# A change to a kernel

A Trainium2 kernel in Tile. Each change is traced through the code before it is run; then its result is given, and at the end why.

## The inputs

From the reference program:

~~~python
kernel_name = 'mk_seq_postln_d1_jaxref_r4_eec7fc'
_drawn_inputs = setup_inputs
def setup_inputs(seed: int=0):
    np.random.seed(seed)
    _w = jnp.asarray
    def _L0_attn_setup():
        import jax, jax.numpy as jnp
        import numpy as np
        B, T, C = (2, 512, 256)
        N_HEAD = 16
        HEAD_DIM = C // N_HEAD
        ATTN_MODE = 'local'
        LOCAL_ATTN_CTX = 64
        def build_mask(n, attn_mode, local_attn_ctx):
            i = jnp.arange(n)[:, None]
            j = jnp.arange(n)[None, :]
            causal = j <= i
            if attn_mode == 'all':
                return causal
            if attn_mode == 'local':
                return causal & (j >= i - local_attn_ctx)
            if attn_mode == 'strided':
                return causal & (j % local_attn_ctx == 0)
            raise ValueError(attn_mode)
        key = jax.random.key(seed)
        k1, k2, k3 = jax.random.split(key, 3)
        s = 0.02
        return {'x': jax.random.normal(k1, (B, T, C), dtype=jnp.float32), 'W_attn': jax.random.normal(k2, (C, 3 * C), dtype=jnp.float32) * s, 'b_attn': jnp.zeros((3 * C,), dtype=jnp.float32), 'W_proj': jax.random.normal(k3, (C, C), dtype=jnp.float32) * s, 'b_proj': jnp.zeros((C,), dtype=jnp.float32)}
    _L0_attn_in = _L0_attn_setup()
    def _L0_ffn_setup():
        import jax, jax.numpy as jnp
        import numpy as np
        LN_EPS = 1e-12
        key = jax.random.key(seed)
        ks = jax.random.split(key, 8)
        B, S, H, I, E = (4, 512, 256, 1024, 8)
        sH = 1.0 / np.sqrt(H)
        sI = 1.0 / np.sqrt(I)
        return {'hidden_states': jax.random.normal(ks[0], (B, S, H), dtype=jnp.float32), 'Wr': jax.random.uniform(ks[1], (E, H), jnp.float32, -sH, sH), 'W1': jax.random.uniform(ks[2], (E, H, I), jnp.float32, -sH, sH), 'b1': jax.random.uniform(ks[3], (E, I), jnp.float32, -sH, sH), 'Wo': jax.random.uniform(ks[4], (I, H), jnp.float32, -sI, sI), 'bo': jax.random.uniform(ks[5], (H,), jnp.float32, -sI, sI), 'gamma': jnp.ones((H,), jnp.float32), 'beta': jnp.zeros((H,), jnp.float32)}
    _L0_ffn_in = _L0_ffn_setup()
    _d = {'L0_attn_x': _L0_attn_in['x'], 'L0_attn_W_attn': _L0_attn_in['W_attn'], 'L0_attn_b_attn': _L0_attn_in['b_attn'], 'L0_attn_W_proj': _L0_attn_in['W_proj'], 'L0_attn_b_proj': _L0_attn_in['b_proj'], 'L0_ffn_Wr': _L0_ffn_in['Wr'], 'L0_ffn_W1': _L0_ffn_in['W1'], 'L0_ffn_b1': _L0_ffn_in['b1'], 'L0_ffn_Wo': _L0_ffn_in['Wo'], 'L0_ffn_bo': _L0_ffn_in['bo'], 'L0_ffn_gamma': _L0_ffn_in['gamma'], 'L0_ffn_beta': _L0_ffn_in['beta']}
    _x0 = _d['L0_attn_x']
    _d['L0_attn_x'] = jax.random.normal(jax.random.fold_in(jax.random.key(seed), 1), (2, 2048, 256), dtype=_x0.dtype)
    del _x0
    return _d
def setup_inputs(seed=0):
    import zlib
    import numpy as np
    out = dict(_drawn_inputs(seed))
    spreads = {'L0_attn_b_attn': (0.0, 0.1),
     'L0_attn_b_proj': (0.0, 0.1),
     'L0_ffn_gamma': (1.0, 0.2),
     'L0_ffn_beta': (0.0, 0.1)}
    factors = {'L0_attn_W_attn': 3.177, 'L0_ffn_b1': 8.0, 'L0_ffn_bo': 5.907}
    for name, (base, spread) in spreads.items():
        noise = np.random.default_rng([zlib.crc32(name.encode()), seed]).standard_normal(out[name].shape)
        drawn = base * np.exp(spread * noise) if base else spread * noise
        out[name] = jnp.asarray(drawn.astype(out[name].dtype))
    for name, factor in factors.items():
        out[name] = (out[name] * factor).astype(out[name].dtype)
    return out
~~~

## The kernel

This version passes the check below. Parts that the changes do not touch are left out, as marked.

~~~python
from contextlib import ExitStack
from functools import partial
import concourse.bass as bass
import concourse.tile as tile
from concourse import mybir
from concourse.bass import ds, ts
from concourse.masks import make_identity
from concourse._compat import with_exitstack
F32 = mybir.dt.float32
BF16 = mybir.dt.bfloat16
I32 = mybir.dt.int32
AF = mybir.ActivationFunctionType
ALU = mybir.AluOpType
AX = mybir.AxisListType
P = 128
CTX = 64
HD = 16
CH = 512
TPC = CH // P
NEG = -1.0e30
GAP = 64
SPLIT = (0, 8, 16, 28, 32)
PIECES = 8
WARM = 16
EARLY = 2
# ... lines 26 to 28 left out
def kernel_body(
    ctx: ExitStack,
# ... lines 31 to 44 left out
):
    nc = tc.nc
    B, T, C = x.shape
    E, _, FF = w1.shape
    KC = C // P
    NH = C // HD
    NT = B * T // P
    TPB = T // P
    NF = FF // P
    NB = (B * T - E) // P + E
    GB = 3
    NA = SPLIT[EARLY] - E + 1
    NFULL = -((E * (P - 1) - B * T) // P)
    ND = NT - NFULL
    NPB = NB - NFULL
    assert C == 256 and NH == 16 and NPB > ND + GB
    xf = x.rearrange("b t c -> (b t) c")
    of = out.rearrange("b t c -> (b t) c")
    const = ctx.enter_context(tc.tile_pool(name="const", bufs=1))
    wpool = ctx.enter_context(tc.tile_pool(name="wpool", bufs=1))
    dram = ctx.enter_context(tc.tile_pool(name="dram", bufs=1, space=bass.MemoryType.DRAM))
    x1_d = dram.tile([B * T, C], F32, name="x1_d")
# ... lines 67 to 77 left out
    fw = ctx.enter_context(tc.tile_pool(name="fw", bufs=1))
    b1_rows = fw.tile([E * NF, P], F32, name="b1_rows")
    b1T = fw.tile([P, E, NF], F32, name="b1T")
    wo_sb = fw.tile([P, NF, C], F32, name="wo_sb")
    bo_bc = fw.tile([P, C], F32, name="bo_bc")
    ga_bc = fw.tile([P, C], F32, name="ga_bc")
    be_bc = fw.tile([P, C], F32, name="be_bc")
    eids, g_idx, s_idx = [], [], []
    for n, name in ((NA, "a"), (NFULL - NA, "b"), (NPB, "c")):
        eids.append(fw.tile([P, n], I32, name=f"eid_{name}"))
    for n, name in ((NA, "a"), (NFULL - NA, "b"), (ND, "c")):
        g_idx.append(fw.tile([P, n], I32, name=f"g_idx_{name}"))
    s_idx = g_idx[0:2] + [fw.tile([P, ND], I32, name="s_idx_c")]
    nblocks = fw.tile([P, 1], I32, name="nblocks")
    begins = fw.tile([P, NPB], I32, name="begins")
    ps_s = ctx.enter_context(tc.tile_pool(name="ps_s", bufs=1, space=bass.MemoryType.PSUM))
    ps_t = ctx.enter_context(tc.tile_pool(name="ps_t", bufs=2, space=bass.MemoryType.PSUM))
    ps_m = ctx.enter_context(tc.tile_pool(name="ps_m", bufs=2, space=bass.MemoryType.PSUM))
    def psum(name):
# ... lines 97 to 103 stand in the diff
    xgs, wbs, bcs, xTs, gTs, phs, pys = {}, {}, {}, {}, {}, {}, {}
    xbos, xbes, experts, picked = {}, {}, {}, {}
    banks_of = {}
    def of_block(tables, b, rows=slice(None)):
        n = 0 if b < NA else 1 if b < NFULL else 2
        at = b - (0, NA, NFULL)[n]
        return tables[n][rows, at : at + 1]
    def gather(b):
        if b < NFULL:
            xg = f6.tile([P, C], F32, tag="xg", name=f"xg_{b}")
        else:
            xg = late["d"].tile([P, C], F32, tag="xd", name=f"xd_{b}")
        nc.gpsimd.indirect_dma_start(
            out=xg,
            out_offset=None,
            in_=x1_d[0 : (SPLIT[EARLY] * P if b < NA else B * T), :],
# ... lines 120 to 122 left out
    def load_weights(b, part=None):
        if part in (None, 0):
# ... lines 125 to 132 left out
        if part is None:
# ... lines 134 to 138 left out
    def residuals(b):
        pool, n = (late["s"], "") if b < NFULL else (late["d"], "d")
        xbos[b] = pool.tile([P, C], F32, tag=f"xbo{n}", name=f"xbo_{b}")
        nc.gpsimd.tensor_tensor(xbos[b], xgs[b], bo_bc, ALU.add)
        xbes[b] = xgs[b] if n else pool.tile([P, C], F32, tag="xbe", name=f"xbe_{b}")
        nc.gpsimd.tensor_tensor(xbes[b], xgs[b], be_bc, ALU.add)
    def turn_in(b):
# ... lines 146 to 149 left out
        if b < NFULL:
            xT = f3.tile([P, KC, P], F32, tag="xgT", name=f"xgT_{b}")
        else:
            xT = late["xT"][:, :, ts(b - NFULL, P)]
        xTs[b] = px, xT
    def keep_in(b):
        px, xT = xTs[b]
        nc.scalar.copy(xT, px[:, 0:C].rearrange("p (k t) -> p k t", k=KC))
    def pick(b):
        at = nc.scalar.value_load(
            begins[0:1, b - NFULL : b - NFULL + 1], min_val=0, max_val=ND * P
        )
        xT = late["x"].tile([P, KC, P], F32, tag="xpT", name=f"xpT_{b}")
        nc.scalar.copy(xT, late["xT"][:, :, ds(at, P)])
        picked[b] = at, xT
    def first_layer(b, units):
        wb, xT = wbs[b], (picked[b][1] if b in picked else xTs[b][1])
        for f in units:
            h = f // (NF // 2)
            if f == 0:
                if b < NFULL:
                    gTs[b] = f2.tile([P, NF, P], F32, tag="gT", name=f"gT_{b}")
                banks_of[b] = 2 * (len(banks_of) % 2)
            if f % (NF // 2) == 0:
                phs[b, h] = ps_s.tile(
                    [P, 4, P], F32, tag=f"s{banks_of[b] + h}", name=f"ph_{b}_{h}"
                )
            for k in range(KC):
                nc.tensor.matmul(
                    phs[b, h][:, f % (NF // 2), :],
                    lhsT=wb[:, k, ts(f, P)], rhs=xT[:, k, :],
                    start=(k == 0), stop=(k == KC - 1),
                )
    def gelus(b, h):
        ph = phs.pop((b, h))
# ... lines 185 to 190 left out
    def second_layer(b):
        gT = gTs.pop(b) if b < NFULL else late["gT"][:, :, ts(b - NFULL, P)]
        py = psum(f"py2_{b}")
        for f in range(NF):
            nc.tensor.matmul(
                py[:, 0:C], lhsT=gT[:, f, :], rhs=wo_sb[:, f, :],
# ... lines 197 to 208 left out
    def finish_block(b, places=s_idx):
        y = late["3"].tile([P, C], F32, tag="y", name=f"y_{b}")
        nc.vector.tensor_tensor(y, pys.pop(b)[:, 0:C], xbos[b], ALU.add)
# ... lines 212 to 219 left out
        res = late["3"].tile([P, C], F32, tag="res", name=f"res_{b}")
        nc.vector.tensor_scalar(res, y, mv[:, 0:1], rs, ALU.subtract, ALU.mult)
        nc.gpsimd.indirect_dma_start(
            out=of[:, :],
            out_offset=bass.IndirectOffsetOnAxis(ap=of_block(places, b), axis=0),
            in_=res,
            in_offset=None,
            bounds_check=B * T - 1,
# ... lines 228 to 230 left out
    with ExitStack() as att:
        aw = att.enter_context(tc.tile_pool(name="aw", bufs=1))
        xp = att.enter_context(tc.tile_pool(name="xp", bufs=2))
        p2 = att.enter_context(tc.tile_pool(name="p2", bufs=2))
        small = att.enter_context(tc.tile_pool(name="small", bufs=4))
        def load_x(c):
            xt = xp.tile([P, TPC, C], F32, tag="xt", name=f"xt_{c}")
            nc.sync.dma_start(
                out=xt, in_=xf[ts(c, CH), :].rearrange("(j p) c -> p j c", p=P)
            )
            return xt
        xts = {0: load_x(0)}
        bst = aw.tile([3 * KC, P], F32, name="bst")
        nc.sync.dma_start(out=bst, in_=b_attn.rearrange("(g p) -> g p", p=P))
        wa = aw.tile([P, KC, 3 * C], F32, name="wa")
        wav = w_attn.rearrange("(k p) f -> p k f", p=P)
        for n in range(3):
            nc.sync.dma_start(out=wa[:, :, ts(n, C)], in_=wav[:, :, ts(n, C)])
        bv_bc = aw.tile([P, C], F32, name="bv_bc")
        nc.sync.dma_start(out=bv_bc, in_=b_attn[2 * C : 3 * C].partition_broadcast(P))
        wrs = aw.tile([E, C], F32, name="wrs")
        nc.sync.dma_start(out=wrs, in_=wr)
        wpj = aw.tile([P, KC, C], F32, name="wpj")
        bp_bc = aw.tile([P, C], F32, name="bp_bc")
# ... lines 255 to 264 left out
        def turn_router():
            pw = psum("pw")
# ... lines 267 to 271 left out
        par_i = aw.tile([P, 1], I32, name="par_i")
        nc.gpsimd.iota(par_i, pattern=[[0, 1]], base=0, channel_multiplier=1)
        nc.vector.tensor_scalar(par_i, par_i, HD, None, ALU.bitwise_and)
        par_f = aw.tile([P, 1], F32, name="par_f")
        nc.vector.tensor_copy(par_f, par_i)
        half = aw.tile([P, 2], F32, name="half")
        unit = HD**-0.5 / HD
        nc.vector.tensor_scalar(half[:, 0:1], par_f, -unit, HD**-0.5, ALU.mult, ALU.add)
        nc.vector.tensor_scalar(half[:, 1:2], par_f, unit, None, ALU.mult)
# ... lines 281 to 288 stand in the diff
            nc.gpsimd.iota(lag_i[part], pattern=[[0, 2], [1, CTX]], base=0, channel_multiplier=-1)
        nc.vector.tensor_copy(row63[:, 0:1], row_i)
        nc.vector.tensor_scalar(row63[:, 0:1], row63[:, 0:1], CTX - 1.0, None, ALU.is_equal)
        nc.vector.tensor_scalar(row63[:, 1:2], row63[:, 0:1], -1.0, 1.0, ALU.mult, ALU.add)
        temps = p2.tile([P, 4, 4, P], F32, tag="pT", name="temps", bufs=1)
        off, lag, one, two = (temps[:, n, 0, :] for n in range(4))
        far = temps[:, 0, 1, :]
        nc.vector.tensor_copy(off, off_i)
        nc.vector.tensor_copy(lag, lag_i.rearrange("p a q -> p (a q)"))
        nc.vector.tensor_scalar(lag, lag, 0.0, row63[:, 0:1], ALU.is_gt, ALU.max)
        m_a = aw.tile([P, P], BF16, name="m_a")
        nc.vector.tensor_scalar(m_a, lag, NEG, None, ALU.mult)
        nc.vector.tensor_scalar(one, off, 0.0, row63[:, 1:2], ALU.is_equal, ALU.mult)
        nc.vector.tensor_scalar(two, off, CTX + 1.0, None, ALU.is_equal)
        nc.vector.tensor_tensor(one, one, two, ALU.subtract)
        nc.vector.tensor_scalar(two, off, 1.5, row63[:, 0:1], ALU.is_gt, ALU.mult)
        nc.vector.tensor_tensor(one, one, two, ALU.add)
        m_b = aw.tile([P, 4, P], BF16, name="m_b")
        nc.vector.tensor_copy(m_b, one.unsqueeze(1).to_broadcast([P, 4, P]))
        m_b = m_b.rearrange("p h c -> p (h c)")
        nc.vector.tensor_scalar(far, off, float(CTX), NEG, ALU.is_gt, ALU.mult)
        nc.vector.tensor_scalar(off, off, 0.0, NEG, ALU.is_lt, ALU.mult)
        nc.vector.tensor_tensor(off, off, far, ALU.add)
        nc.vector.memset(off[low, 0:CTX], NEG)
        m_first = aw.tile([P, 4, P], BF16, name="m_first")
        nc.vector.tensor_copy(m_first, off.unsqueeze(1).to_broadcast([P, 4, P]))
        m_first = m_first.rearrange("p h c -> p (h c)")
        pw = psum("warm")
        for n in range(WARM):
            nc.tensor.transpose(pw[:, 0:P], ident, ident)
        bqkv = aw.tile([P, 3 * KC], F32, name="bqkv")
        pb = psum("pb")
        nc.tensor.transpose(pb[:, 0 : 3 * KC], bst, ident[0 : 3 * KC, 0 : 3 * KC])
        nc.vector.tensor_copy(bqkv, pb[:, 0 : 3 * KC])
        bq1 = aw.tile([P, KC], F32, name="bq1")
# ... lines 324 to 343 stand in the diff
                            lhsT=axT[c][:, k, ts(2 * part + a, P)],
# ... lines 345 to 358 stand in the diff
                ks[c] = p2.tile([P, KC, CTX + CH], F32, tag="k", name=f"k_{c}")
                if first:
                    nc.gpsimd.memset(ks[c][:, :, 0:CTX], 0.0)
                else:
                    nc.gpsimd.tensor_copy(ks[c][:, :, 0:CTX], ks[c - 1][:, :, CH : CH + CTX])
            else:
                vs[c] = p2.tile([P, TPC, NH // 2, 3, HD], F32, tag="v", name=f"v_{c}")
                nc.gpsimd.memset(vs[c][:, :, :, 1, :].rearrange("p j m d -> p (j m) d"), 0.0)
                vh[c] = p2.tile([P, TPC, NH // 2, 3, HD], F32, tag="h", name=f"h_{c}")
                if first:
                    nc.gpsimd.memset(vh[c][0:CTX, 0].rearrange("p m s d -> p (m s d)"), 0.0)
        def keep(c, piece, part):
            pm = pxs.pop((c, piece, part))
            if piece == 0:
                if part == 0:
                    nc.scalar.copy(axT[c][:, part, :], pm)
                else:
                    nc.vector.tensor_copy(axT[c][:, part, :], pm)
            elif piece == 1:
                bias = bqkv[:, part : part + 1]
                if part == 0:
                    nc.scalar.activation(
                        qs[c][:, part, 1, :], pm, AF.Identity,
                        bias=bq1[:, part : part + 1], scale=half[:, 1:2],
                    )
                else:
                    nc.vector.tensor_scalar(
                        qs[c][:, part, 1, :], pm, bias, half[:, 1:2], ALU.add, ALU.mult
                    )
                nc.vector.tensor_scalar(
                    qs[c][:, part, 0, :], pm, bias, half[:, 0:1], ALU.add, ALU.mult
                )
            elif piece == 2:
                f = KC + part
                if part == 0:
                    nc.scalar.activation(
                        ks[c][:, part, CTX : CTX + CH], pm, AF.Identity,
                        bias=bqkv[:, f : f + 1], scale=1.0,
                    )
                else:
                    nc.vector.tensor_scalar(
                        ks[c][:, part, CTX : CTX + CH], pm, bqkv[:, f : f + 1], None, ALU.add
                    )
            else:
                for a in range(2):
                    nc.vector.tensor_tensor(
                        vs[c][:, 2 * part + a, :, 0::2, :],
                        pm[:, ts(a, C)].rearrange("p (m s d) -> p m s d", s=2, d=HD),
# ... lines 407 to 411 left out
                if part == 0 and c % (TPB // TPC) > 0:
                    nc.sync.dma_start(
                        out=h[low, 0].rearrange("p m s d -> p (m s d)"),
                        in_=vs[c - 1][high, TPC - 1].rearrange("p m s d -> p (m s d)"),
                    )
                t0, t1 = 2 * part, 2 * part + 2
                t2 = min(t1 + 1, TPC)
# ... lines 419 to 425 left out
        def scores(i):
            c, j = divmod(i, TPC)
            banks[i] = {}
            for r in range(4):
                sc = ps_s.tile([P, 4, P], F32, tag=f"s{r}", name=f"s_{i}_{r}")
# ... lines 431 to 438 left out
            for g in range(KC):
                for o in range(2):
                    for r in range(4):
                        rows = slice(32 * r, 32 * r + 32)
                        for a in range(2):
                            t0 = j * P + a * CTX
                            nc.tensor.matmul(
                                banks[i][r][a * CTX : (a + 1) * CTX, 2 * g + o, :],
                                lhsT=qs[c][rows, g, o, t0 : t0 + CTX],
# ... lines 448 to 451 left out
        def row_max(i, r):
            if r == 0:
                probs[i] = p2.tile([P, 4, 4, P], F32, tag="pr", name=f"pr_{i}", bufs=3)
                maxes[i] = small.tile([P, 4, 4], F32, tag="nm", name=f"nm_{i}")
            nc.vector.tensor_reduce(maxes[i][:, r, :], banks[i][r], AX.X, ALU.max, negate=True)
# ... lines 457 to 462 left out
        def fold(i, pair):
            pr = probs[i]
            if pair == 0:
                sums[i] = p2.tile([P, NH, P // 2], F32, tag="fd", name=f"fd_{i}")
            fd = sums[i]
            two = slice(2 * pair, 2 * pair + 2)
            nc.gpsimd.tensor_tensor(
                fd[:, 8 * pair : 8 * pair + 8, :],
                pr[:, two, :, 0:CTX].rearrange("p r x c -> p (r x) c"),
                pr[:, two, :, CTX:P].rearrange("p r x c -> p (r x) c"), ALU.add,
            )
            if pair == 1:
                n = P // 4
                while n >= 8:
                    nc.gpsimd.tensor_tensor(
                        fd[:, :, 0:n], fd[:, :, 0:n], fd[:, :, n : 2 * n], ALU.add
                    )
                    n //= 2
# ... lines 481 to 490 stand in the diff
                ri.rearrange("p (r g o) -> p r g o", r=4, g=KC).unsqueeze(4).to_broadcast(
                    [P, 4, KC, 2, HD]
                ),
            )
            rTs[i] = rw
        def turn(i, r):
            if r == 0:
                pTs[i] = p2.tile([P, 4, 4, P], F32, tag="pT", name=f"pT_{i}", bufs=1)
            pt = ps_t.tile([P, 4, P], F32, tag="pt", name=f"pt_{i}_{r}")
# ... lines 500 to 502 left out
        def keep_turned(i, r):
            pt = pts.pop((i, r))
# ... lines 505 to 508 left out
        def weigh(i):
            c, j = divmod(i, TPC)
            pT = pTs.pop(i)
            pa = psum(f"pa_{i}")
            values = [t[c][:, j].rearrange("p m s d -> p m (s d)") for t in (vh, vs)]
            for g in range(KC):
                for a in range(2):
                    for o in range(2):
                        for r in range(4):
                            nc.tensor.matmul(
                                pa[32 * r : 32 * r + 32, g * P + a * CTX : g * P + (a + 1) * CTX],
                                lhsT=values[a][:, 4 * g + r, o * HD : o * HD + 32],
                                rhs=pT[:, r, 2 * g + o, a * CTX : (a + 1) * CTX],
# ... lines 522 to 524 left out
        def keep_weighed(i):
            av = p2.tile([P, KC, P], F32, tag="av", name=f"av_{i}", bufs=3)
            nc.scalar.copy(av.rearrange("p g t -> p (g t)"), pas.pop(i)[:, 0:C])
            avs[i] = av
        def turn_inverse(i):
            pt = ps_t.tile([P, 4, P], F32, tag="pt", name=f"pr1_{i}")
            rw = rTs.pop(i).rearrange("p g r o d -> p g (r o d)")
            for g in range(KC):
                nc.tensor.transpose(pt[:, g, :], rw[:, g, :], ident)
            rTs[i] = pt
        def normalise(i):
            nc.vector.tensor_tensor(avs[i], avs[i], rTs.pop(i)[:, 0:KC, :], ALU.mult)
        def join(i):
            c, j = divmod(i, TPC)
            av = avs.pop(i)
            py = ps_t.tile([P, 4, P], F32, tag="pt", name=f"py_{i}")
            py = py.rearrange("p a b -> p (a b)")
            for k in range(KC):
                nc.tensor.matmul(
                    py[:, 0:C], lhsT=av[:, k, :], rhs=wpj[:, k, :],
                    start=(k == 0), stop=(k == KC - 1),
                )
            s = xbs[c][:, j, :]
            nc.vector.tensor_tensor(s, py[:, 0:C], s, ALU.add)
# ... lines 549 to 552 left out
            norms[i] = mv
        def norm_scale(i):
            mv = norms[i]
            rs = small.tile([P, 1], F32, tag="rs", name=f"rs_{i}")
            nc.gpsimd.tensor_tensor(rs, mv[:, 1:2], eps_block, ALU.add)
            nc.gpsimd.tensor_tensor(rs, rs, minus_half, ALU.pow)
            norms[i] = mv, rs
# ... lines 560 to 566 stand in the diff
            nc.sync.dma_start(out=x1_d[ts(i, P), :], in_=x1)
            x1s[i] = x1
        def turn_x1(i):
            c, j = divmod(i, TPC)
            if j == 0:
                x1Ts[c] = p2.tile([P, TPC, KC, P], F32, tag="x1T", name=f"x1T_{c}", bufs=1)
            pt = ps_t.tile([P, 4, P], F32, tag="pt", name=f"px1_{i}")
            x1 = x1s.pop(i)
            for k in range(KC):
                nc.tensor.transpose(pt[:, k, :], x1[:, ts(k, P)], ident)
            pts[i] = pt
        def keep_x1(i):
            c, j = divmod(i, TPC)
            nc.scalar.copy(x1Ts[c][:, j], pts.pop(i)[:, 0:KC, :])
        def route(c):
            pl = ps_t.tile([P, 4, P], F32, tag="pt", name=f"pl_{c}")
            for k in range(KC):
                for j in range(TPC):
                    nc.tensor.matmul(
# ... lines 586 to 592 stand in the diff
            pl = ps_t.tile([P, 4, P], F32, tag="pt", name=f"pl1_{c}")
            nc.tensor.transpose(pl[:, 0, :], x1Ts.pop(c), ident)
            nc.vector.tensor_copy(
                logits[:, ts(c, TPC), :],
                pl[:, 0, :].rearrange("p (j e) -> p j e", e=32)[:, :, 0:E],
            )
        logits = rt.tile([P, NT, E], F32, name="logits")
        hots, ranks, carry, pads = {}, {}, {}, {}
        lows = rt.tile([P, NT], F32, name="lows")
        highs = rt.tile([P, NT], I32, name="highs")
# ... lines 603 to 609 stand in the diff
            return ti, tf
        def routing_constants():
            e_rank = iota([P, E], [[-1, E]], E, 0, "e_rank")[1]
            e_gap = iota([P, E], [[GAP, E]], 0, 0, "e_gap")[1]
            col = iota([P, P], [[1, P]], 0, 0, "col")
            own = iota([P, 1], [[0, 1]], 0, 1, "own")[1]
            tile1 = iota([P, NT], [[1, NT]], 1, 0, "tile1")[1]
            before = rt.tile([P, P], BF16, name="before")
# ... lines 618 to 622 left out
            ones = rt.tile([P, P], BF16, name="ones")
            nc.gpsimd.memset(ones, 1.0)
            one_e = rt.tile([P, E], F32, name="one_e")
            nc.gpsimd.memset(one_e, 1.0)
            none = rt.tile([P, E], F32, name="none")
            nc.gpsimd.memset(none, 0.0)
            carry[-1] = none
            for n, (t0, t1) in enumerate(lots):
                pads[n] = rt.tile([P, t1 - t0 + 1, E], BF16, name=f"oh_{n}")
                nc.gpsimd.memset(pads[n][:, t1 - t0, :], 0.0)
            return e_rank, col, own, before, ones, one_e, tile1, e_gap
        def hot(n):
# ... lines 635 to 637 left out
            top = rt.tile([P, w], F32, name=f"top_{n}")
            nc.vector.tensor_reduce(top, lg, AX.X, ALU.max)
            yield
            eq = rt.tile([P, w, E], F32, name=f"eq_{n}")
# ... lines 642 to 649 left out
            first = rt.tile([P, w], F32, name=f"first_{n}")
            nc.vector.tensor_reduce(first, eq, AX.X, ALU.max)
            yield
            oh = pads[n]
            nc.vector.tensor_tensor(
                oh[:, 0:w, :], eq, first.unsqueeze(2).to_broadcast([P, w, E]), ALU.is_equal
            )
            hots[n] = oh, first
# ... lines 658 to 674 left out
        def places(n):
# ... lines 676 to 678 left out
            pos = rt.tile([P, w + 1, E], F32, name=f"pos_{n}")
            nc.vector.tensor_tensor(
                pos, ranks.pop(n), carry[n - 1].unsqueeze(1).to_broadcast([P, w + 1, E]),
# ... lines 682 to 685 left out
            sel = rt.tile([P, w, E], F32, name=f"sel_{n}")
            nc.vector.tensor_tensor(sel, pos[:, 0:w, :], oh[:, 0:w, :], ALU.mult)
            yield
            r = rt.tile([P, w], F32, name=f"r_{n}")
            nc.vector.tensor_reduce(r, sel, AX.X, ALU.add)
            yield
            spot = rt.tile([P, w], I32, name=f"spot_{n}")
            nc.vector.tensor_copy(spot, r)
            yield
            low = rt.tile([P, w], I32, name=f"low_{n}")
# ... lines 696 to 701 left out
        def one_hots(engine, t):
            col = consts[1][1]
            pool = rt if t < SPLIT[EARLY] else late["r"]
# ... lines 705 to 707 left out
        def late_one_hots(engine, t0, t1):
# ... lines 709 to 713 left out
        def listed(n, ends):
            b = (NA, NFULL - NA, NPB)[n]
            col = consts[1][1]
            done = (late["r"] if n else rt).tile([P, b, E], F32, name=f"done_{n}")
# ... lines 718 to 724 left out
            ef = rt.tile([P, b], F32, name=f"ef_{n}")
# ... lines 726 to 731 left out
            label = rt.tile([P, b], F32, name=f"label_{n}")
# ... lines 733 to 737 left out
        def marked(n, label, base):
# ... lines 739 to 741 left out
            at = rt.tile([P, w], F32, name=f"at_{n}")
# ... lines 743 to 758 left out
        def marks_of(n, label, at):
# ... lines 760 to 762 left out
            for t in range(0, w, 16):
                some = slice(t, t + 16)
# ... lines 765 to 780 left out
        def table(n):
# ... lines 782 to 793 left out
            if n == 2:
                nc.vector.tensor_copy(s_idx[2], g_idx[2])
                some = slice(ND - GB, ND)
                nc.vector.tensor_scalar(s_idx[2][:, some], g_idx[2][:, some], beyond, None, ALU.add)
        def counted(n, cnt, more):
            whole = rt.tile([P, E], I32, name=f"whole_{n}")
            nc.vector.tensor_scalar(whole, cnt, more, None, ALU.add)
            yield
            nc.vector.tensor_scalar(whole, whole, 7, None, ALU.logical_shift_right)
            yield
            nblk = rt.tile([P, E], F32, name=f"nblk_{n}")
            nc.vector.tensor_copy(nblk, whole)
            yield
            return nblk
        taken = rt.tile([P, E], F32, name="taken")
        def first_blocks():
            one_e = consts[5]
            full = yield from counted(0, carry[EARLY - 1], 0.0)
            ends = rt.tile([P, E], F32, name="ends_0")
# ... lines 813 to 815 left out
            base = rt.tile([P, E], F32, name="base_0")
# ... lines 817 to 823 left out
        def other_blocks():
# ... lines 825 to 828 left out
            ends = rt.tile([P, E], F32, name="ends_1")
# ... lines 830 to 832 left out
            first = rt.tile([P, E], F32, name="first_of")
            nc.vector.tensor_tensor(first, ends, left, ALU.subtract)
            yield
            base = rt.tile([P, E], F32, name="base_1")
            nc.vector.tensor_tensor(base, first, taken, ALU.subtract)
            yield
            yield from marked(1, label, base)
            nc.vector.tensor_scalar(first, first, -1.0, float(NFULL - NA), ALU.mult, ALU.add)
            yield
            nc.vector.scalar_tensor_tensor(first, first, 0.0, left, ALU.max, ALU.min)
            yield
            nc.vector.tensor_tensor(taken, taken, first, ALU.add)
            yield
        beyond = rt.tile([P, 1], F32, name="beyond")
        def rest_blocks():
            one_e, e_gap, col = consts[5], consts[7], consts[1][1]
            cnt = carry[len(lots) - 1]
            names = ("ends_2", "count", "stop", "begin", "base_2")
            ends, count, stop, begin, base = [rt.tile([P, E], F32, name=k) for k in names]
# ... lines 852 to 856 left out
            nc.vector.tensor_scalar(nblocks, ends[:, E - 1 : E], float(NFULL), None, ALU.add)
            yield
            nc.vector.tensor_scalar(
                beyond, ends[:, E - 1 : E], float(NPB - GB), float(2 * B * T),
# ... lines 861 to 863 left out
            nc.vector.scalar_tensor_tensor(count, taken, -float(P), cnt, ALU.mult, ALU.add)
            yield
            nc.vector.tensor_tensor_scan(stop, one_e, count, 0.0, ALU.mult, ALU.add)
            yield
            nc.vector.tensor_tensor(begin, stop, count, ALU.subtract)
# ... lines 869 to 872 left out
            nc.vector.scalar_tensor_tensor(base, base, -float(P), begin, ALU.mult, ALU.add)
# ... lines 874 to 894 left out
            full, place, rank = [rt.tile([P, NT], F32, name=k) for k in ("full", "place", "rk")]
            yield from of_expert(full, taken, 2)
            yield from of_expert(place, begin, 3)
# ... lines 898 to 905 left out
            spot = rt.tile([P, 2, NT], I32, name="late_spot")
# ... lines 907 to 913 left out
            late_lows.append(full)
# ... lines 915 to 920 left out
            n = E * NF
            nc.tensor.transpose(pb1[:, 0, 0:n], b1_rows, ident[0:n, 0:n])
            nc.vector.tensor_copy(b1T.rearrange("p e f -> p (e f)"), pb1[:, 0, 0:n])
        ET = mybir.EngineType
        order = ctx.enter_context(ExitStack())
        order.enter_context(
# ... lines 927 to 937 stand in the diff
                project(0, n, part)
                keep(0, n, part)
            if n == 0:
                load_rest()
        def quick_sums(i, r):
            if r == 0:
# ... lines 944 to 958 stand in the diff
        def rest(task):
            for _ in running[task]:
                pass
        for n in range(len(lots)):
# ... lines 963 to 995 stand in the diff
            row_max(t, 0)
            if i == 0:
                consts = routing_constants()
                for r in range(1, 4):
                    row_max(t, r)
                for r in range(2):
# ... lines 1002 to 1014 stand in the diff
                    fold(t, pair)
                continue
            if i == 3:
                turn_router()
            if u is not None:
# ... lines 1020 to 1036 stand in the diff
                task()
            if u is not None:
                turn(u, 2)
# ... lines 1040 to 1049 stand in the diff
            if w is not None:
                turn_inverse(w)
                normalise(w)
            if t == NT - 1:
# ... lines 1054 to 1062 stand in the diff
            if t < NT - 1:
                fold(t, 1)
            if u is not None:
                keep_weighed(u)
            if z is not None:
                turn_x1(z)
                keep_x1(z)
            if i == TPC:
                load_experts()
            if i == 2 * TPC:
                turn_biases()
            if i >= TPC + 3 and (i - 3) % TPC == 0:
                turn_logits((i - 3) // TPC - 1)
            for task in plan.get(i, ()):
                task()
            if t == NT - 1:
# ... lines 1079 to 1088 stand in the diff
        lot = len(lots) - 2
        tiles = list(range(*lots[lot]))
        norm_scale(z)
        for n in range(4 * (NT - 27), 3 * PIECES):
            load_weights(n // PIECES, n % PIECES)
        turn_in(0)
        keep_in(0)
# ... lines 1096 to 1109 left out
        norm(z)
        join(w)
        norm_scale(w)
# ... lines 1113 to 1124 left out
        rest(("hot", lot))
        rank(lot)
        norm(w)
        some(("places", lot), 1)
# ... lines 1129 to 1131 left out
        norm_scale(u)
# ... lines 1133 to 1137 left out
        norm(u)
        rest(("places", lot))
# ... lines 1140 to 1142 left out
        route(NT // TPC - 1)
# ... lines 1144 to 1148 left out
        turn_logits(NT // TPC - 1)
        second_layer(0)
    late["s"] = ctx.enter_context(tc.tile_pool(name="fls", bufs=4))
    late["r"] = ctx.enter_context(tc.tile_pool(name="flr", bufs=1))
    late["3"] = ctx.enter_context(tc.tile_pool(name="fl3", bufs=3))
    late["d"] = ctx.enter_context(tc.tile_pool(name="fld", bufs=ND))
    late["x"] = ctx.enter_context(tc.tile_pool(name="flx", bufs=3))
    late["xT"] = late["r"].tile([P, KC, (ND + 1) * P], F32, name="late_xT")
    late["gT"] = late["r"].tile([P, NF, (ND + 1) * P], F32, name="late_gT")
# ... lines 1158 to 1167 stand in the diff
        if at < len(line):
            load_weights(line[at])
    def block(b):
        last = finish_block(b - 1)
        next(last)
        for task in beside.get((b, 0), ()):
            task()
        if b + 3 < NFULL:
            gather(b + 3)
        if b + 1 < NFULL:
# ... lines 1178 to 1180 left out
        next(last)
        next(last)
        next(last)
        for task in beside.get((b, 1), ()):
            task()
        if b + 1 < NFULL:
# ... lines 1187 to 1189 left out
        if b + 2 < NFULL:
            turn_in(b + 2)
            keep_in(b + 2)
        for n in firsts[b]:
            if n >= NFULL:
# ... lines 1195 to 1198 left out
        n = b - begin + 1 + NFULL
        if NFULL <= n < NFULL + ND:
# ... lines 1201 to 1203 left out
        for m in firsts.get(b + 1, ()):
            if m >= NFULL:
                pick(m)
        next(last)
        for task in beside.get((b, 2), ()):
            task()
        if begin - 2 <= b < begin - 2 + ND:
            gather(b - begin + 2 + NFULL)
        second_layer(b)
    lot = len(lots) - 1
    beside = {
        (1, 0): [partial(rest, ("hot", lot))],
        (1, 2): [partial(rank, lot)] + [partial(one_hots, nc.gpsimd, t) for t in tiles[:4:2]],
        (2, 0): [partial(rest, ("places", lot))],
        (2, 1): [partial(one_hots, nc.vector, t) for t in range(*lots[lot], 2)]
        + [partial(some, "others", 3)],
        (2, 2): [partial(one_hots, nc.gpsimd, t) for t in tiles[4:8:2]],
        (3, 0): [partial(some, "others", 6)],
        (3, 1): [partial(some, "others", 9)],
        (3, 2): [partial(one_hots, nc.gpsimd, t) for t in tiles[8::2]],
# ... lines 1224 to 1240 stand in the diff
        )
    beside[8, 2] = [partial(nc.gpsimd.memset, late["xT"][:, :, ND * P :], 0.0)]
    def close(blocks, places):
        last = iter(())
        for b in blocks:
            if b not in pys:
                second_layer(b)
            this = finish_block(b, places)
            next(this)
            next(this)
            next(last, None)
            next(this)
            next(this)
            last = this
        next(last)
# ... lines 1256 to 1258 left out
    for b in range(1, NFULL):
        block(b)
    close(range(NFULL - 1, NT), s_idx)
    order.close()
    needed = nc.values_load(nblocks[0:1, 0:1], min_val=0, max_val=NB)
    with tc.If(needed > main):
        with tc.manual_schedule(engines={ET.PE, ET.DVE, ET.Activation, ET.Pool, ET.SP}):
            for b in range(main, NB):
                load_weights(b)
                pick(b)
            for b in range(main, NB):
# ... lines 1270 to 1272 left out
            close(range(NT - GB, NT), g_idx)
# ... lines 1274 to 1278 left out
def kernel(**inputs):
# ... lines 1280 to 1286 left out
    for name in _INS:
        a = _np.ascontiguousarray(inputs[name])
        arrays[f"in_{name}_dram"] = a
        args.append(nc.dram_tensor(f"in_{name}_dram", a.shape, _mybir.dt.from_np(a.dtype), kind="ExternalInput").ap())
    for i, (shape, dtype) in enumerate(_OUTS):
        dt = _mybir.dt.from_np(_np.dtype(dtype))
        args.append(nc.dram_tensor(f"out_{i}_dram", shape, dt, kind="ExternalOutput").ap())
# ... lines 1294 to 1298 left out
~~~

## The check

Each version is built for the chip and then run in the instruction-level simulator with its race detector on. The run must end, and the outputs must be finite and agree with the reference within bounds. A version can fail by a data race, a semaphore race, a deadlock, NaN or inf, wrong values, a read of memory that it has not written, or a refusal by the build. The simulator fills memory that was never written with NaN and refuses most reads of bytes that still belong to an earlier tile. Tile gives a tile its slot at its first write; tiles of one tag take their slots in the order in which the code first writes them, while other ready work may be reordered; a deadlock over slots is found when the kernel is built.

## Change 1, to the kernel above

~~~diff
--- before.py
+++ after.py
@@ -97,7 +97,7 @@
         return ps_m.tile([P, 512], F32, tag="pm", name=name)
     f2 = ctx.enter_context(tc.tile_pool(name="f2", bufs=2))
     f3 = ctx.enter_context(tc.tile_pool(name="f3", bufs=3))
-    f6 = ctx.enter_context(tc.tile_pool(name="f6", bufs=5))
+    f6 = ctx.enter_context(tc.tile_pool(name="f6", bufs=4))
     fs = ctx.enter_context(tc.tile_pool(name="fs", bufs=4))
     late = {}
     rt = ctx.enter_context(tc.tile_pool(name="rt", bufs=1))
@@ -281,8 +281,9 @@
         low, high = slice(0, CTX), slice(CTX, P)
         row63 = aw.tile([P, 2], F32, name="row63")
         row_i = aw.tile([P, 1], I32, name="row_i")
-        off_i = aw.tile([P, P], I32, name="off_i")
-        lag_i = aw.tile([P, 2, CTX], I32, name="lag_i")
+        tempi = p2.tile([P, 4, 4, P], I32, tag="pr", name="tempi", bufs=3)
+        off_i = tempi[:, 0, 0, :]
+        lag_i = tempi[:, 0, 1, :].rearrange("p (a q) -> p a q", a=2)
         for part in (low, high):
             nc.gpsimd.iota(row_i[part], pattern=[[0, 1]], base=0, channel_multiplier=1)
             nc.gpsimd.iota(off_i[part], pattern=[[1, P]], base=0, channel_multiplier=-1)
@@ -324,20 +325,22 @@
         nc.vector.tensor_scalar(bq1, bqkv[:, 0:KC], half[:, 1:2], None, ALU.mult)
         qs, ks, vs, vh, xbs, axT, x1s, x1Ts, pxs = {}, {}, {}, {}, {}, {}, {}, {}, {}
         pts, banks, probs, maxes, sums, pTs, pas, rTs, avs, norms = [{} for _ in range(10)]
-        def project(c, piece, part):
-            pm = psum(f"pj_{c}_{piece}_{part}")
+        def project(c, piece, part, halves=(0, 1)):
+            if halves[0] == 0:
+                pxs[c, piece, part] = psum(f"pj_{c}_{piece}_{part}")
+            pm = pxs[c, piece, part]
             if piece == 0:
                 for j in range(TPC):
                     nc.tensor.transpose(pm[:, ts(j, P)], xts[c][:, j, ts(part, P)], ident)
             elif piece in (1, 2):
                 f = (piece - 1) * KC + part
-                for k in range(KC):
+                for k in halves:
                     nc.tensor.matmul(
                         pm, lhsT=wa[:, k, ts(f, P)], rhs=axT[c][:, k, :],
                         start=(k == 0), stop=(k == KC - 1),
                     )
             else:
-                for a in range(2):
+                for a in halves:
                     for k in range(KC):
                         nc.tensor.matmul(
                             pm[:, ts(a, C)],
@@ -345,14 +348,10 @@
                             rhs=wa[:, k, 2 * C : 3 * C],
                             start=(k == 0), stop=(k == KC - 1),
                         )
-            pxs[c, piece, part] = pm
         def prepare(c, piece):
             first = c % (TPB // TPC) == 0
             if piece == 0:
-                if c + 1 < B * T // CH:
-                    xts[c + 1] = load_x(c + 1)
-                axT[c] = p2.tile([P, KC, CH], F32, tag="xT", name=f"xT_{c}", bufs=1)
-                xbs[c] = xp.tile([P, TPC, C], F32, tag="xb", name=f"xb_{c}")
+                axT[c] = p2.tile([P, KC, CH], F32, tag="xT", name=f"xT_{c}")
             elif piece == 1:
                 qs[c] = p2.tile([P, KC, 2, CH], F32, tag="q", name=f"q_{c}")
             elif piece == 2:
@@ -481,10 +480,13 @@
         def inverse(i):
             sm = small.tile([P, NH], F32, tag="sm", name=f"sm_{i}")
             nc.vector.tensor_reduce(sm, sums.pop(i)[:, :, 0:8], AX.X, ALU.add)
-            spread_inverse(i, sm)
-        def spread_inverse(i, sm):
+            invert(i, sm)
+        def invert(i, sm):
             ri = small.tile([P, NH], F32, tag="ri", name=f"ri_{i}")
             nc.vector.reciprocal(ri, sm)
+            rTs[i] = ri
+        def spread_inverse(i):
+            ri = rTs.pop(i)
             rw = p2.tile([P, KC, 4, 2, HD], F32, tag="rw", name=f"rw_{i}")
             nc.gpsimd.tensor_copy(
                 rw.rearrange("p g r o d -> p r g o d"),
@@ -560,7 +562,7 @@
         def norm(i):
             c, j = divmod(i, TPC)
             mv, rs = norms.pop(i)
-            x1 = xp.tile([P, C], F32, tag="x1", name=f"x1_{i}", bufs=3)
+            x1 = xp.tile([P, C], F32, tag="x1", name=f"x1_{i}")
             nc.vector.tensor_scalar(
                 x1, xbs[c][:, j, :], mv[:, 0:1], rs, ALU.subtract, ALU.mult
             )
@@ -586,7 +588,7 @@
                         pl[32 * j : 32 * j + 32, 0, :], lhsT=wrT[:, k, :], rhs=x1Ts[c][:, j, k, :],
                         start=(k == 0), stop=(k == KC - 1),
                     )
-            lT = p2.tile([P, P], F32, tag="lT", name=f"lT_{c}")
+            lT = p2.tile([P, P], F32, tag="lT", name=f"lT_{c}", bufs=1)
             nc.scalar.copy(lT, pl[:, 0, :])
             x1Ts[c] = lT
         def turn_logits(c):
@@ -603,7 +605,11 @@
         rows, late_rows, late_lows = {}, {}, []
         lots = list(zip(SPLIT[:-1], SPLIT[1:]))
         def iota(shape, pattern, base, cm, name):
-            ti = rt.tile(shape, I32, name=f"{name}_i")
+            if shape == [P, P]:
+                ti = p2.tile([P, NH, P // 2], I32, tag="fd", name=f"{name}_i")
+                ti = ti.rearrange("p a b -> p (a b)")[:, 0:P]
+            else:
+                ti = rt.tile(shape, I32, name=f"{name}_i")
             nc.gpsimd.iota(ti, pattern=pattern, base=base, channel_multiplier=cm)
             tf = rt.tile(shape, F32, name=name)
             nc.gpsimd.tensor_copy(tf, ti)
@@ -927,11 +933,14 @@
             tc.manual_schedule(engines={ET.PE, ET.DVE, ET.Activation, ET.Pool, ET.SP})
         )
         def add_bias(c, tiles=TPC, first=0):
+            if first == 0:
+                xbs[c] = xp.tile([P, TPC, C], F32, tag="xb", name=f"xb_{c}")
             some = slice(first, first + tiles)
             nc.gpsimd.tensor_tensor(
                 xbs[c][:, some], xts[c][:, some],
                 bp_bc.unsqueeze(1).to_broadcast([P, tiles, C]), ALU.add,
             )
+        xts[1] = load_x(1)
         for n in range(3):
             prepare(0, n)
             for part in range(2):
@@ -944,15 +953,27 @@
                 sums[i] = small.tile([P, NH], F32, tag="sm", name=f"sm_{i}")
             nc.vector.tensor_reduce(sums[i][:, ts(r, 4)], probs[i][:, r], AX.X, ALU.add)
             if r == 3:
-                spread_inverse(i, sums.pop(i))
-        parts = [(c, n, p) for c in range(1, NT // TPC) for n in range(TPC) for p in range(2)]
-        work, at = {0: parts[:4]}, 4
-        for i in range(1, NT - 2):
-            count = 2 if i < NT - TPC - 4 else 1
-            work[i] = parts[at : at + count]
-            at += count
-        assert at == len(parts)
-        plan, spread, running = {}, {}, {}
+                invert(i, sums.pop(i))
+                spread_inverse(i)
+        parts = [(c, n, p) for c in range(1, NT // TPC) for n in range(1, TPC) for p in range(2)]
+        line = iter(parts[2:])
+        def whole():
+            return next(line) + ((0, 1),)
+        work = {i: [None, None] for i in range(NT)}
+        for i in range(1, NT - 1):
+            c = i // TPC + (1 if i % TPC == 0 else 2)
+            if i % 2 == 0 and c < NT // TPC:
+                work[i] = [(c, 0, 0 if i % TPC else 1, (0, 1)), whole()]
+            elif i == 3 or NT - 7 <= i < NT - 3:
+                one = next(line)
+                work[i] = [one + ((0,),), one + ((1,),)]
+            elif i == NT - 3:
+                one = next(line)
+                work[i][1], work[i + 1][1] = one + ((0,),), one + ((1,),)
+            elif i < NT - 3:
+                work[i] = [whole(), whole()]
+        assert next(line, None) is None
+        plan, spread, early, running = {}, {}, {}, {}
         def some(task, count):
             for _ in range(count):
                 next(running[task], None)
@@ -963,33 +984,29 @@
             running["hot", n], running["places", n] = hot(n), places(n)
         running["first"], running["others"] = first_blocks(), other_blocks()
         running["rest"] = rest_blocks()
-        def put(at, *call):
-            plan.setdefault(at, []).append(partial(*call))
+        def put(at, *call, to=plan):
+            to.setdefault(at, []).append(partial(*call))
         for n, (t0, t1) in enumerate(lots[:EARLY]):
             at = t1 + 4
-            put(at, some, ("hot", n), 3)
-            put(at + 1, rest, ("hot", n))
+            put(at, some, ("hot", n), 3, to=early)
+            put(at + 1, rest, ("hot", n), to=early)
             put(at + 2, rank, n)
             put(at + 2, some, ("places", n), 1)
-            put(at + 3, some, ("places", n), 3)
-            put(at + 4, rest, ("places", n))
+            put(at + 3, some, ("places", n), 3, to=early)
+            put(at + 4, rest, ("places", n), to=early)
             for t in range(t0, t1, 2):
                 spread[at + 5 + (t - t0) // 2] = [partial(one_hots, nc.gpsimd, t)]
-        at = SPLIT[EARLY] + 6
-        for n in range(7):
-            put(at + n, some, "first", 1 if n < 3 else 3)
-        put(at + 7, rest, "first")
-        put(at + 8, table, 0)
+        at = SPLIT[EARLY] + 7
+        for n in range(6):
+            put(at + n, some, "first", 3 if n < 5 else 2, to=early)
+        put(at + 6, rest, "first", to=early)
+        put(at + 7, table, 0)
         for n in range(4 * (NT - 27)):
             put(27 + n // 4, load_weights, n // PIECES, n % PIECES)
-        put(NT - 1, some, ("hot", EARLY), 3)
+        put(NT - 1, some, ("hot", EARLY), 3, to=early)
         for i in range(NT):
             t, u, w, z = (n if n >= 0 else None for n in range(i, i - 4, -1))
-            todo = work.get(i, [])
-            slots = [None] * (2 - len(todo)) + todo
-            for part in todo:
-                if part[2] == 0 and i > 0:
-                    prepare(*part[:2])
+            slots = work[i]
             if w is not None:
                 inverse(w)
             scores(t)
@@ -1002,13 +1019,14 @@
                     exps(t, r)
                 for n in ((0, 3), (1, 0), (1, 1)):
                     prepare(*n)
-                for part in [(0, 3, 0), (0, 3, 1)] + todo[:2]:
+                for part in ((0, 3, 0), (0, 3, 1), (1, 0, 0), (1, 0, 1)):
                     project(*part)
                     keep(*part)
                 add_bias(0)
+                xts[2] = load_x(2)
                 for r in range(2, 4):
                     exps(t, r)
-                for part in todo[2:]:
+                for part in parts[:2]:
                     project(*part)
                     keep(*part)
                 for pair in range(2):
@@ -1020,17 +1038,31 @@
                 turn(u, 0)
                 keep_turned(u, 0)
                 turn(u, 1)
+            if z is not None:
+                norm_scale(z)
+            if w is not None:
+                spread_inverse(w)
+            for part in slots:
+                if part and part[2] == 0 and part[3][0] == 0:
+                    prepare(*part[:2])
+            if i >= TPC - 1 and i % TPC in (0, TPC - 1):
+                c = (i + 1) // TPC
+                if c < NT // TPC:
+                    add_bias(c, 2, 2 if i % TPC == 0 else 0)
+                if i % TPC == 0 and c + 2 < NT // TPC:
+                    xts[c + 2] = load_x(c + 2)
             exps(t, 0)
             row_max(t, 1)
             if u is not None:
                 keep_turned(u, 1)
             if z is not None:
-                norm_scale(z)
+                norm(z)
             if slots[0]:
                 project(*slots[0])
             exps(t, 1)
             row_max(t, 2)
-            row_max(t, 3)
+            if slots[0]:
+                row_max(t, 3)
             if t < NT - 1:
                 fold(t, 0)
             for task in spread.get(i, ()):
@@ -1040,10 +1072,10 @@
                 keep_turned(u, 2)
                 turn(u, 3)
                 keep_turned(u, 3)
-            if slots[0]:
-                keep(*slots[0])
-            if z is not None:
-                norm(z)
+            if not slots[0]:
+                row_max(t, 3)
+            if slots[0] and slots[0][3][-1] == 1:
+                keep(*slots[0][:3])
             exps(t, 2)
             if slots[1]:
                 project(*slots[1])
@@ -1054,9 +1086,12 @@
                 for b in range(2):
                     gather(b)
                 inverse(u)
+                spread_inverse(u)
                 quick_sums(t, 0)
-            if slots[1]:
-                keep(*slots[1])
+            for task in early.get(i, ()):
+                task()
+            if slots[1] and slots[1][3][-1] == 1:
+                keep(*slots[1][:3])
             if u is not None:
                 weigh(u)
             exps(t, 3)
@@ -1079,10 +1114,6 @@
                 quick_sums(t, 1)
             if w is not None:
                 join(w)
-            if i >= NT - TPC:
-                add_bias(i // TPC, 1, i % TPC)
-            elif todo[-1:] and todo[-1][1:] == (3, 1):
-                add_bias(todo[-1][0])
             if z is not None and z % TPC == TPC - 1:
                 route(z // TPC)
         u, w, z = NT - 1, NT - 2, NT - 3
@@ -1158,10 +1189,13 @@
     main = NB - GB
     firsts = {b: [b + 1] for b in range(-1, NFULL - 1)}
     firsts[NFULL - 1] = []
-    begin = 2 * NFULL - main + 1
+    begin = 2 * NFULL - main + 2
+    at = NFULL
     for b in range(begin, NFULL):
-        firsts[b].append(b - begin + NFULL)
-    firsts[NFULL - 1].append(main - 1)
+        n = 2 if b >= NFULL - 2 else 1
+        firsts[b] += range(at, at + n)
+        at += n
+    assert at == main
     line = [b for n in sorted(firsts) for b in firsts[n]]
     def first_done(b):
         at = line.index(b) + 3
@@ -1224,17 +1258,16 @@
         (4, 0): [partial(some, "others", 3)],
         (4, 1): [partial(rest, "others")],
         (5, 2): [partial(table, 1)],
-        (13, 0): [partial(table, 2)],
+        (14, 0): [partial(table, 2)],
     }
     for b in range(5, 10):
         beside[b, 0] = [partial(some, "rest", 4)]
         beside[b, 1] = [partial(some, "rest", 6)]
     beside[9, 1] = [partial(rest, "rest")]
-    for b in range(10, 13):
+    for b in range(10, 14):
         at = 8 * (b - 10)
         beside[b, 0] = [partial(late_one_hots, nc.vector, at, at + 3)]
         beside[b, 1] = [partial(late_one_hots, nc.vector, at + 3, at + 8)]
-        beside[b, 2] = [partial(late_one_hots, nc.gpsimd, 3 * b - 6, min(3 * b - 3, NT))]
     for b in range(4, 8):
         beside.setdefault((b, 2), []).append(
             partial(nc.gpsimd.memset, late["gT"][:, 2 * b - 8 : 2 * b - 6, (ND - GB) * P :], 0.0)
~~~

### Trace

1. Hunks in order.
 - f6 bufs 5→4 (tag xg).
 - off_i and lag_i become views of tempi (p2, tag "pr").
 - project gains `halves`, with the pxs entry made at the first half.
 - prepare loses its load_x and xb lines, and xT goes from 1 to 2 buffers.
 - inverse is split into invert and spread_inverse.
 - x1 goes from 3 to 2 buffers, lT from 2 to 1.
 - The [P,P] iota integer moves to tag "fd".
 - add_bias allocates xb; load_x(1) stands up front.
 - parts and work are rebuilt; an `early` dictionary is added.
 - The loop is reordered: norm_scale, norm, spread_inverse, prepare, add_bias, load_x, row_max 3, keeps and early tasks.
 - begin and firsts change, table 2 moves to (14, 0), and late_one_hots run on the vector engine only.

2. Space, per partition. xT adds 2·512·4 = 4096 bytes. Removed: xg 1024, off_i and lag_i 1024, x1 1024, lT 512, the col integer 512, in all 4096. The net is zero, so no new lack of space arises from the printed shapes.

3. Work count. NT = 32 and there are 8 chunks. parts holds 7·3·2 = 42; two go at i=0, which leaves 40. Even i from 2 to 24 take 12; i=3 takes 1; 25..28 take 4; 29 takes 1; odd i from 1 to 23 except 3 take 11·2 = 22. The sum is 40, so `assert next(line, None) is None` holds.

4. Order of projections.
 - i=1 takes (1,2,0),(1,2,1); i=2 (2,0,0),(1,3,0); i=3 (1,3,1) in halves; i=4 (2,0,1),(2,1,0). Does (2,1,0) read axT[2] before part 1 is kept? `keep(*slots[0][:3])` stands before `project(*slots[1])`, so it does not.
 - Middle: i=5 gives (2,1,1),(2,2,0), i=6 (3,0,0),(2,2,1), i=7 (2,3,0),(2,3,1). scores(8) finds q and k ready.
 - End: (7,2,1) at 27, (7,3,0) at 28, and (7,3,1) half at 29, half at 30. weigh(30) comes at i=31, after that keep.

5. A half-filled PSUM tile. At i=29 pj_7_3_1 holds one of the two "pm" buffers, and pa_28 takes the other and is released by keep_weighed. At i=30 slots[0] is None, slots[1] projects half 1 with no new tile, and keep pops it before weigh(29) asks for one. Each half of piece 3 has its own start and stop over its own columns. For pieces 1 and 2, `start=(k == 0)` clears once and k=1 accumulates; the other matmuls between go to other banks, whose bits the Trainium skill's PSUM page says a `first_mm` leaves alone.

6. xt, xb and x1.
 - load_x(c+2) at i=4c follows the second add_bias(c); (c,0,1) was projected at i=4(c-1), so the slot of xt_c is free. (3,0,0) at i=6 follows load_x(3) at i=4.
 - xb_c is first written at i=4c-1; the last norm of chunk c-2 is tile 4c-5, at i=4c-2. join of tile 4c is at i=4c+2.
 - x1_z is made and turned in one iteration, so two buffers suffice.

7. tempi and col. tempi is read by the copies into off, lag and row63's neighbours, all before probs need a third "pr" slot. The col integer is copied at once by gpsimd and frees "fd". Both views cover exactly the bytes the iotas write: off_i 128 columns, lag_i 2·64.

8. rTs. inverse(w) leaves ri, spread_inverse(w) pops it and leaves rw, and turn_inverse(w) comes later. At i=31 inverse(u) and spread_inverse(u) are paired. quick_sums pairs them too.

9. Tail. NFULL = 25, NB = 39, main = 36, begin = 50-36+2 = 16. b=16..22 give one each and 23, 24 two each: 11, so at = 36 and the assertion holds. Late tile 25 is turned at b=15 and tile 31 at b=21. pick(32), pick(33) come at b=22. Three xpT buffers carry two picks per block. gather(25) falls at the end of block 14, after table 2 at (14, 0). The vector one-hots cover 0..31 in four blocks of eight.

10. The early tasks. They run after project(*slots[1]) and before weigh(u); `turn_logits((i - 3) // TPC - 1)` and the plan tasks stand after weigh. Does an early task read what turn_logits writes in the same iteration?
 - Lot 0 (tiles 0..7): hot at i=12; chunk 1's logits come at i=11. In time.
 - Lot 1 (tiles 8..15): hot at i=20; chunk 3 comes at i=19. In time.
 - first starts at i=23 early, behind places(1)'s three steps listed earlier in that same list; carry[1] comes from pos, issued at 22. In time.
 - Lot 2 (SPLIT 16..28): `put(NT - 1, some, ("hot", EARLY), 3, to=early)` is at i=31. At i=31, (31-3)%4 = 0, so turn_logits(28//4 - 1 = 6) runs in this iteration and writes `logits[:, ts(6, TPC), :]`, tiles 24..27. That is after the early loop.

11. Is there an earlier writer of tiles 24..27? route(6) runs when z=27, at i=30, and leaves lT only; the sole printed writer of logits is the copy in turn_logits, once per chunk. logits is a one-buffer tile of rt. hot(2) issues `nc.vector.tensor_reduce(top, lg, AX.X, ALU.max)` within its first three steps. The line binding lg is left out; its width w and the output `top` [P, w] with w = t1-t0 = 12 (as pads[n] is sized) make lg the lot's tiles 16..27.
 Both are DVE instructions under manual_schedule including ET.DVE, kept in written order, so the read comes first. Dependency tracking would only put the later write behind the read; it cannot supply the value. In the old code the put went to plan, whose loop follows turn_logits, so this read is newly misplaced.

12. Weighing. Steps 2 to 9 close. The read at i=31 of four tiles of logits never written is certain on every schedule. The bytes carry the NaN fill, so the same fault could be reported as NaN, but the act met first is the read of unwritten memory. The forecast is a failure by such a read, with NaN as the neighbouring label.

Verdict before the run: it reads memory that it has not written, or goes out of bounds (chance of passing: 5 in 100).

### Result

The version read memory that it had not written, or went out of bounds.

~~~text
RuntimeError: Attempt to read data for sbuf tensor logits_209 (id: 46) accessed memory that's partially uninitialized
~~~

## Trying a fix

Steps 10 and 11 already found this fault. The tensor of the message, `logits_209`, is the tile `logits`. It is partially uninitialized because tiles 24..27 are written by turn_logits(6), at i=31, only after the early `("hot", EARLY)` task has read tiles 16..27.

~~~diff
--- before.py
+++ after.py
@@ -1004,5 +1004,5 @@
         for n in range(4 * (NT - 27)):
             put(27 + n // 4, load_weights, n // PIECES, n % PIECES)
-        put(NT - 1, some, ("hot", EARLY), 3, to=early)
+        put(NT - 1, some, ("hot", EARLY), 3)
         for i in range(NT):
             t, u, w, z = (n if n >= 0 else None for n in range(i, i - 4, -1))
~~~

The task returns to plan, whose loop stands after `turn_logits` in iteration 31, so tiles 24..27 are written before the reduction reads them. Lots 0 and 1 have their last logits at i=11 and i=19, before i=12 and i=20, and stay early. No tile or byte is added. The remaining risk is a later fault that this read hid, such as one in the rebuilt tail; its counts close, so a pass is likely. Chance of passing: 90 in 100.

The patched version passed the check.

The run confirms the order: the patched version passed in the simulator and was not run on a chip. The patch cures the fault. It gives up the early place of lot 2's three steps; the other tasks stay in `early`. Calling `turn_logits` before the `early` loop is another place, since route(6) leaves lT at i=30; that was not run. That the task reads tiles 16..27 rests on the left-out binding of `lg`, which the cause states as fact.

## Why change 1 failed

The rule comes from the code's own order: tracking dependencies cannot put a read after a write that is issued later. The passing kernel was protected by keeping this task in `plan`, whose loop follows `turn_logits`.

On a chip (not run) the reduction would take stale SBUF bytes and could route four tiles of tokens to wrong experts.

The trace in hindsight. The forecast was right, by the real cause: step 10 raised the question of `turn_logits` against the early tasks, and step 11 found no earlier writer.

A phrase in step 7 is false: tempi is read by "the copies into off, lag and row63's neighbours". `row63` is filled from `row_i`, a separate `aw` tile; tempi feeds only `off` and `lag`.

The 40 projections, main = 36, the 4096 bytes and the iteration numbers of the deciding steps 10 and 11 recount correctly.

Step 11 inferred the binding of `lg` from widths, as it said; the message fits that reading but does not name the instruction. Step 10's claim that carry[1] is set at 22 rests on left-out lines. The patched version's pass shows that the other reorderings get through the check.

To carry over. When a task moves to an earlier point inside a loop iteration, find the iteration and the line at which the last slice it reads is written; here lots 0 and 1 had a spare iteration, and lot 2 had none.
